# A change to a kernel

A Trainium2 kernel in raw Bass. Each change is traced through the code before it is run; then its result is given, and at the end why.

## The inputs

From the reference program:

~~~python
kernel_name = 'mk_recurrent_d1_jaxref_r8_94d95e'
~~~

The reference program's inputs, by name, type and shape:

~~~text
L0_attn_x: float32 [4, 512, 256]
L0_attn_Wq: float32 [256, 2048]
L0_attn_Wk: float32 [256, 512]
L0_attn_Wv: float32 [256, 512]
L0_attn_Wo: float32 [2048, 256]
L0_ffn_gate_w: float32 [16, 256]
L0_ffn_w_gate_up: float32 [16, 256, 352]
L0_ffn_w_down: float32 [16, 176, 256]
L0_ffn_shared_gate_up: float32 [256, 704]
L0_ffn_shared_down: float32 [352, 256]
~~~

## The kernel

This version passes the check below. Parts that the changes do not touch are left out, as marked.

~~~python
from contextlib import ExitStack
import concourse.bass as bass
from concourse import mybir
F32 = mybir.dt.float32
F16 = mybir.dt.float16
BF16 = mybir.dt.bfloat16
U32 = mybir.dt.uint32
ACT = mybir.ActivationFunctionType
ALU = mybir.AluOpType
AX = mybir.AxisListType
P = 128
B, S, D = 4, 512, 256
KC = D // P
TOK = B * S
NT = TOK // P
QT = S // P
NH, NKV, DH = 16, 4, 128
GH = NH // NKV
NG = B * NKV
E_ROUTED, INTER, TOP_K = 16, 176, 2
E_SHARED = 2
HC = INTER // 2
GU = 2 * INTER
WG, WD = KC * GU, 2 * D
# ... lines 25 to 27 left out
SHARED_W = SHARED_WG + len(SHARED_ROWS) * D
assert SHARED_W <= E_SHARED * WE and len(SHARED_ROWS) <= 4 and SHARED_ROWS[:-1] == [P] * (len(SHARED_ROWS) - 1)
R_TILES = (TOP_K * TOK + E_ROUTED * (P - 1)) // P
E_GROUPS = -(-R_TILES // 4)
TAGS = 4
DX = D + TAGS
# ... lines 34 to 51 left out
PT_UNIT_COLS = [(0, 512), (512, 512), (1024, 256)]
P_AT = [0, 128, 384, 768]
PCOLS = 1280
# ... lines 55 to 63 stand in the diff
ITEMS_LAST = ["v", "o0", "o1", "o2", "o3"]
ITEMS_EPILOGUE = ["o0", "o1", "o2", "o3"]
SCATTER_FROM, LOOP_FROM, LOOP_TO, LATE = 8, 9, 13, NG - 2
# ... lines 67 to 74 stand in the diff
LOGITS_AT = {(1, 0): 0, (3, 0): 1, (4, 0): 2, (4, 3): 3}
class Round:
    def __init__(self, i, kind="loop"):
        self.i, self.kind = i, kind
        self.first, self.last, self.prologue = kind == "first", kind == "last", kind == "prologue"
        self.early = i if isinstance(i, int) and 0 <= i < LOOP_FROM else None
        self.late = kind == "late"
        self.items = {"prologue": ITEMS_PROLOGUE, "epilogue": ITEMS_EPILOGUE, "last": ITEMS_LAST}.get(kind, ITEMS_LOOP)
        if self.early is not None:
            self.items = EARLY_ITEMS[i]
        loop, before_loop = len(ITEMS_LOOP), len(ITEMS_PROLOGUE) + sum(len(m) for m in EARLY_ITEMS)
        if self.prologue:
            start = self.base = 0
        elif self.early is not None:
            start = self.base = len(ITEMS_PROLOGUE) + sum(len(m) for m in EARLY_ITEMS[:i])
# ... lines 90 to 94 left out
    def item(self, name):
        return self.base + self.items.index(name) + 1
    def bank(self, name):
        return (self.odd + self.items.index(name)) % 2
# ... lines 99 to 121 left out
        self.after = like - ROUTED_END - FIRST_PAIR if like >= ROUTED_END else -GROUPS
# ... lines 123 to 151 left out
def build(nc, x, wq, wk, wv, wo, gate_t, w_gate_up, w_down, shared_gu, shared_down, rope, ident, mask, iota, tri, rows, digits, out):
    with ExitStack() as ctx:
        def sb(name, shape, dt):
            return ctx.enter_context(nc.sbuf_tensor(name, shape, dt))
        def sem(name):
# ... lines 157 to 163 stand in the diff
        iota_f = sb("iota_f", [P, R_TILES], F32)
        digit = sb("digit", [P, E_GROUPS + 1], F32)
        digit_b = sb("digit_b", [P, E_GROUPS], BF16)
        tab = sb("tab", [P, 4, S], F32)
        s_sb = sb("s_sb", [P, NT * D], F32)
        row_id = sb("row_id", [P, NT + R_TILES], F32)
        own_slot = row_id[:, NT:]
        row_sb = sb("row_sb", [P, NT * DX], F32)
# ... lines 172 to 178 stand in the diff
        var = sb("var", [P, NT], F32)
# ... lines 180 to 186 stand in the diff
        logit = sb("logit", [P, NT, E_ROUTED], F32)
        top = sb("top", [P, NT, 8], F32)
        topi = sb("topi", [P, NT, 8], U32)
# ... lines 190 to 247 left out
        expert_s = [expert_at.bitcast(F16), expert_at.bitcast(BF16)]
        xT_from = taken[0]
        xT = [split(KC * P) for _ in range(4)]
        xT_all = [arena[:, xT_from + r * KC * P:xT_from + (r + 1) * KC * P].bitcast(BF16) for r in range(4)]
        ys = carve(4 * D, F32).rearrange("p (r d) -> p r d", r=4)
# ... lines 253 to 261 left out
        nmax = sb("nmax", [P, 2, QT], F32)
        waited = sb("waited", [P, 2, len(SCORE_UNITS)], F32)
        rsum = sb("rsum", [P, 2, QT], F32)
        rinv = sb("rinv", [P, 2, QT], F32)
        x_back = stage[:, 0:NT * D].rearrange("p (t d) -> p t d", d=D)
        back = expert_at[:, 0:NT * TOP_K * D].rearrange("p (t k d) -> p t k d", t=NT, k=TOP_K)
        xs_dram = nc.dram_tensor("xs_dram", (R_TILES * P, DX), F32).ap()
        ys_dram = nc.dram_tensor("ys_dram", ((TOP_K * NT + R_TILES) * P, D), F32).ap()
        bank = [ctx.enter_context(nc.psum_tensor(f"bank{n}", [P, 512], F32)) for n in range(8)]
        score_bank, pt_bank, o_bank, misc_bank = bank[0:3], bank[3:5], bank[5], bank[6:8]
        gu_bank, hT_bank, y_bank = bank[0:2], bank[2:4], bank[4:6]
        xnT_bank = bank[6:8]
        x_in, ident_in, const_in, tab_in, gate_in = [sem("x_in0"), sem("x_in1"), sem("x_in2")], sem("ident_in"), sem("const_in"), sem("tab_in"), sem("gate_in")
        stage_in = [sem(f"stage_in{n}") for n in range(NSTG)]
        const_cast, zeroed, filled, fill_out, mask_zero = sem("const_cast"), sem("zeroed"), sem("filled"), sem("fill_out"), sem("mask_zero")
        w_hi, w_lo = sem("w_hi"), sem("w_lo")
        var_ready, rooted = sem("var_ready"), sem("rooted")
        gate_lo, scaled, xn_first, xn_ready, xnT_ps, xnT_hi, xnT_lo = sem("gate_lo"), sem("scaled"), sem("xn_first"), sem("xn_ready"), sem("xnT_ps"), sem("xnT_hi"), sem("xnT_lo")
        rt, topped, rt_shift, rt_exp, rt_sum = sem("rt"), sem("topped"), sem("rt_shift"), sem("rt_exp"), sem("rt_sum")
        indexed, picked, differ, selected, chosen, weighed, tagged = (
            sem("indexed"), sem("picked"), sem("differ"), sem("selected"), sem("chosen"), sem("weighed"), sem("tagged"))
        scanned, ranked, held_ready, over_ready, tiles_known, offset_ready, slotted, to_sum = (
            sem("scanned"), sem("ranked"), sem("held_ready"), sem("over_ready"), sem("tiles_known"), sem("offset_ready"), sem("slotted"), sem("to_sum"))
        copied, placed, slots_out, slot_tagged = sem("copied"), sem("placed"), sem("slots_out"), sem("slot_tagged")
        aggregated, newton, rows_hi, rows_lo, rows_zero, xnT_in = sem("aggregated"), sem("newton"), sem("rows_hi"), sem("rows_lo"), sem("rows_zero"), sem("xnT_in")
        passed_known, meta_read = sem("passed_known"), sem("meta_read")
        slots_ready, tile_known = sem("slots_ready"), sem("tile_known")
        rows_ready, rows_split, scattered, rows_known = sem("rows_ready"), sem("rows_split"), sem("scattered"), sem("rows_known")
        meta_in = sem("meta_in")
        scores, maxed, exped, inverted, normed = sem("scores"), sem("maxed"), sem("exped"), sem("inverted"), sem("normed")
        pt_ps, pt_hi, pt_lo = sem("pt_ps"), sem("pt_hi"), sem("pt_lo")
        pv, o_hi, o_lo = sem("pv"), sem("o_hi"), sem("o_lo")
        misc_ps, misc_free = sem("misc_ps"), sem("misc_free")
        rot_add, rot_hi, rot_lo, v_hi = sem("rot_add"), sem("rot_hi"), sem("rot_lo"), sem("v_hi")
        shared_in, shared_hi, shared_w = sem("shared_in"), sem("shared_hi"), sem("shared_w")
        expert_in = [sem(f"expert_in{n}") for n in range(ERING)]
        expert_hi, expert_low = sem("expert_hi"), sem("expert_low")
        xs_in = [sem(f"xs_in{n}") for n in range(4)]
        ys_out = [sem(f"ys_out{n}") for n in range(4)]
        ys_ready = sem("ys_ready")
        gu_ps, silued, hidden, hT_ps, hT_hi, hT_lo, down_ps, y_done = (
            sem("gu_ps"), sem("silued"), sem("hidden"), sem("hT_ps"), sem("hT_hi"), sem("hT_lo"), sem("down_ps"), sem("y_done"))
        back_in = [sem(f"back_in{n}") for n in range(GROUPS)]
        x_again = sem("x_again")
        pair_sum, ffn_sum, gate_act, gated, summed, stored = sem("pair_sum"), sem("ffn_sum"), sem("gate_act"), sem("gated"), sem("summed"), sem("stored")
        PASSES = ((0, 0), (0, 1), (1, 0))
        W_CHUNKS = ["k", "q0", "v", "q1", "q2", "o0", "q3", "o1", "o2", "o3"]
# ... lines 309 to 318 left out
        X_TILES = (slice(0, QT), slice(QT, 2 * QT), slice(2 * QT, NT))
        LATER = slice(QT, NT)
# ... lines 321 to 323 left out
        def token_tiles(b):
            return slice(b * QT, (b + 1) * QT)
        def row_halves(t):
            return row_t[:, t, 0:D // 2].bitcast(F16), row_t[:, t, D // 2:D].bitcast(BF16)
# ... lines 328 to 352 left out
        def _(sp):
            x_t, x_at = x.rearrange("b (t p) d -> p (b t) d", p=P), xn_t
            def load_weights(n):
# ... lines 356 to 362 left out
                if n >= NSTG:
                    sp.wait_ge(w_lo, n - NSTG + 1)
                sp.dma_start(w_stage(n).rearrange("p (c n) -> p c n", n=host.shape[2]), host).then_inc(stage_in[n % NSTG], 16)
            def load_x(g):
                sp.dma_start(x_at[:, X_TILES[g]], x_t[:, X_TILES[g]]).then_inc(x_in[g], 16)
            load_x(0)
            sp.dma_start(ident_f[:], ident).then_inc(ident_in, 16)
            load_weights(0)
            load_weights(1)
            sp.dma_start(tab[:], rope.rearrange("a p s -> p a s")).then_inc(tab_in, 16)
# ... lines 373 to 375 left out
            for dst, host in ((mask_f, mask), (tri_f, tri), (iota_f[:], iota), (row_id[:], rows), (digit[:], digits)):
                sp.dma_start(dst, host).then_inc(const_in, 16)
# ... lines 378 to 380 left out
            sp.wait_ge(filled, 1)
            xs_tiles = xs_dram.rearrange("(t p) d -> p t d", p=P)
            for c in range(FILLS):
                n = min(FILL_TILES, R_TILES - c * FILL_TILES)
# ... lines 385 to 390 stand in the diff
                    at = SHARED_AT + half * WG + c * GU
                    sp.dma_start(stage[:, at:at + GU].rearrange("p (w n) -> p w n", w=2),
                                 shared_gu[c * P:(c + 1) * P, :].rearrange("p (w n) -> p w n", w=2)[:, :, half * INTER:(half + 1) * INTER]
                                 ).then_inc(shared_in, 16)
            full, at = len(SHARED_ROWS) - 1, SHARED_AT + SHARED_WG
            sp.dma_start(stage[:, at:at + full * D].rearrange("p (c n) -> p c n", c=full),
                         shared_down[0:full * P, :].rearrange("(c p) n -> p c n", p=P)).then_inc(shared_in, 16)
            sp.dma_start(stage[0:SHARED_ROWS[-1], at + full * D:at + (full + 1) * D], shared_down[full * P:, :]).then_inc(shared_in, 16)
            for e in range(E_ROUTED):
                if e == ERING - E_SHARED:
                    sp.wait_ge(shared_w, 2)
                if e >= ERING:
                    sp.wait_ge(expert_low, e - ERING + 1)
                at = e % ERING * WE
                sp.dma_start(stage[:, at:at + WG].rearrange("p (c n) -> p c n", c=KC),
                             w_gate_up[e].rearrange("(c p) n -> p c n", p=P)).then_inc(expert_in[e % ERING], 16)
                sp.dma_start(stage[0:HC, at + WG:at + WE].rearrange("p (c n) -> p c n", c=2),
                             w_down[e].rearrange("(c p) n -> p c n", p=HC)).then_inc(expert_in[e % ERING], 16)
                if e == ERING - 1:
                    sp.wait_ge(scattered, SCATTERED)
                    sp.dma_start(meta[:], xs_tiles[:, :, D:DX]).then_inc(meta_in, 16)
            def load_rows(m, k):
                host = xs_dram[bass.ds(m * P, P), 0:D].bitcast(BF16)
                sp.dma_start_transpose(xT_all[k].rearrange("p (c t) -> p c t", t=P), host).then_inc(xs_in[k], 16)
            sp.wait_ge(misc_free, ATTENTION_ITEMS)
            for m in range(4):
                load_rows(m, m)
            for m in range(4, R_TILES):
                sp.wait_ge(gu_ps, SH_FIRST + m - 3)
                load_rows(m, m % 4)
            sp.wait_ge(expert_low, E_ROUTED)
            sp.dma_start(x_back, x_t).then_inc(x_again, 16)
            sp.wait_ge(down_ps, SH_TILES + R_TILES)
            for n in range(4):
                sp.wait_ge(ys_out[n], 16 * ((R_TILES + 3 - n) // 4))
            ys_t = ys_dram[0:TOP_K * TOK, :].rearrange("(t p k) d -> p t k d", p=P, k=TOP_K)
            for g in range(GROUPS):
                t = slice(g * BACK, (g + 1) * BACK)
                sp.dma_start(back[:, t], ys_t[:, t]).then_inc(back_in[g], 16)
            out_t = out.rearrange("b (t p) d -> p (b t) d", p=P)
            for g in range(GROUPS):
                sp.wait_ge(summed, g + 1)
                t = slice(g * BACK, (g + 1) * BACK)
                sp.dma_start(out_t[:, t], s_sb[:, t.start * D:t.stop * D].rearrange("p (t d) -> p t d", d=D)).then_inc(stored, 16)
            sp.wait_ge(stored, 16 * GROUPS)
        @block.gpsimd
        def _(pool):
            pool.memset(fill[:, 0:D + 2], 0.0).then_inc(zeroed, 1)
            pool.memset(fill[:, D + 2:D + 3], float(TOP_K * TOK - 1))
            pool.memset(fill[:, D + 3:DX], -1.0).then_inc(filled, 1)
            pool.memset(ones_b[:], 1.0).then_inc(zeroed, 1)
            pool.memset(mask_b[:, 0:S - P], 0.0).then_inc(mask_zero, 1)
# ... lines 443 to 447 left out
            pool.wait_ge(xn_first, QT)
            for n in range(W_EARLY):
                weights_lo(n)
            def rotate_sum(name, item):
                buf = ROT_BUF[name]
                pool.wait_ge(misc_free, item)
# ... lines 454 to 474 left out
            def shared_lo(half):
                pool.wait_ge(shared_hi, half + 1)
# ... lines 477 to 484 left out
            def split_lo(b):
                hi, lo = row_halves(token_tiles(b))
                pool.wait_ge(rows_hi, b + 1)
                pool.tensor_tensor(lo, xn_t[:, token_tiles(b), :], hi, ALU.subtract).then_inc(rows_lo, 1)
            def clear_sum(b):
                pool.wait_ge(rows_lo, b + 1)
                pool.memset(s_sb[:, b * QT * D:(b + 1) * QT * D], 0.0).then_inc(rows_zero, 1)
            def refine_roots():
# ... lines 493 to 497 left out
                pool.tensor_tensor(r, inv, inv, ALU.mult).then_inc(newton, 1)
                pool.wait_ge(newton, 1)
                pool.tensor_tensor(r, r, v, ALU.mult).then_inc(newton, 1)
                pool.wait_ge(newton, 2)
                pool.tensor_scalar(r, r, -0.5, 1.5, ALU.mult, ALU.add).then_inc(newton, 1)
                pool.wait_ge(newton, 3)
                pool.tensor_tensor(inv, inv, r, ALU.mult).then_inc(newton, 1)
                pool.wait_ge(newton, 4)
                pool.tensor_tensor(shift[:, LATER], mv[:, LATER, 0], inv, ALU.mult).then_inc(newton, 1)
                pool.wait_ge(newton, 5)
# ... lines 508 to 511 left out
            def tag_slots():
                pool.wait_ge(slots_ready, 1)
                pool.tensor_scalar(row_t[:, :, D + 3], slot_to[:, :, 1], 1.0, None, ALU.add).then_inc(slot_tagged, 1)
# ... lines 515 to 531 left out
            def shift_logits():
                pool.wait_ge(topped, QT)
                pool.tensor_tensor(prob[:], logit[:], top[:, :, 0:1].to_broadcast(TE), ALU.subtract).then_inc(rt_shift, 1)
            def choose():
                pool.wait_ge(indexed, QT)
# ... lines 537 to 554 left out
            def tag():
                pool.wait_ge(rt_sum, 2)
                for n in range(TOP_K):
                    pool.tensor_tensor(row_t[:, :, D + n], weight[:, n, :], zsum[:], ALU.mult)
                pool.tensor_copy(row_t[:, :, D + 2], row_id[:, 0:NT])
# ... lines 560 to 580 left out
            def ahead_of_division(rd, j):
# ... lines 582 to 585 left out
                if (rd.early, j) in WEIGHTS_AT:
                    weights_lo(WEIGHTS_AT[rd.early, j])
                if rd.first and j == 2:
# ... lines 589 to 600 stand in the diff
                    choose()
                if rd.early == 5 and j == 3:
                    select()
# ... lines 604 to 622 left out
            def round_(rd):
                for j in range(GH - 1):
                    if j == 0:
                        rotate_sum("q3", rd.base)
                    elif not rd.last:
                        rotate_sum(f"q{j - 1}", rd.item(f"q{j - 1}"))
                    ahead_of_division(rd, j)
                    divide(rd.head(j + 1), (j + 1) % 2)
                    if j == 2 and not rd.last:
                        rotate_sum("k", rd.item("k"))
                    if j == 0:
                        rotate_lo("q3", rd.i * 5 + 5)
# ... lines 635 to 638 left out
                if not rd.last:
                    rotate_lo("k", rd.rot("k"))
                    rotate_sum("q2", rd.item("q2"))
                    ahead_of_division(rd, GH - 1)
                    divide(rd.head(GH), 0)
                    rotate_lo("q2", rd.rot("q2"))
# ... lines 645 to 657 left out
        def _(act):
            act.dma_start(gate_f[:], gate_t.rearrange("(c p) e -> p c e", p=P)).then_inc(gate_in, 16)
            act.wait_ge(gate_in, 16)
            act.copy(gate_s[0][:], gate_f[:].rearrange("p c e -> p (c e)")).then_inc(const_cast, 1)
            def weights_hi(n):
                act.wait_ge(stage_in[n % NSTG], 16 * (n // NSTG + 1))
                act.copy(w_split(n)[0], w_stage(n)).then_inc(w_hi, 1)
            def normalise(b, half):
                act.wait_ge(scaled, 1)
                for t in range(b * QT + 2 * half, b * QT + 2 * half + 2):
                    ins = act.activation(xn_t[:, t, :], xn_t[:, t, :], ACT.Identity, scale=rstd[:, t:t + 1], bias=shift[:, t:t + 1])
                ins.then_inc(xn_ready, 1)
            def split_hi(b):
                if b == 0:
                    act.wait_ge(xn_first, QT)
                else:
                    act.wait_ge(xn_ready, 2 * b)
# ... lines 675 to 688 stand in the diff
            weights_hi(0)
            weights_hi(1)
            for c in range(KC):
# ... lines 692 to 699 stand in the diff
                act.wait_ge(rot_add, count)
                dst = kT[0] if name == "k" else qT[0][:, int(name[1]) * S:(int(name[1]) + 1) * S]
                act.copy(dst, rot_a[bufs[name]]).then_inc(rot_hi, 1)
            def value_hi(rd):
                act.wait_ge(misc_ps, rd.item("v"))
                act.copy(v_s[0], misc_bank[rd.bank("v")][:]).then_inc(v_hi, 1)
# ... lines 706 to 714 left out
            def probs_hi(h, j, units):
                for u in units:
                    at, cols = PT_UNIT_COLS[u]
                    act.wait_ge(pt_ps, h * 3 + u + 1)
                    act.copy(pT[j % 2][0][:, at:at + cols], pt_bank[(3 * j + u) % 2][:, 0:cols]).then_inc(pt_hi, 1)
            def count_passed():
# ... lines 721 to 723 left out
                act.copy(tile_b[:], tile_e[:]).then_inc(tile_known, 1)
            def slots_in():
                act.wait_ge(slots_ready, 1)
                act.copy(slot_u[:], slot_to[:].rearrange("p t n -> p (t n)")).then_inc(slots_out, 1)
            def output_hi(rd, j):
                act.wait_ge(pv, rd.head(j) + 1)
                act.copy(oT[0][:, o_cols(rd, j)], o_bank[:]).then_inc(o_hi, 1)
            rotate_hi("k", PROLOGUE.rot("k"))
            act.wait_ge(const_in, 16 * 5)
            act.copy(mask_b[:, S - P:S], mask_f).then_inc(const_cast, 1)
            act.copy(tri_b[:], tri_f).then_inc(const_cast, 1)
            act.copy(digit_b[:], digit[:, 0:E_GROUPS]).then_inc(const_cast, 1)
            rotate_hi("q0", PROLOGUE.rot("q0"))
            exponentials(0, 0, (0,))
            rotate_hi("q1", PROLOGUE.rot("q1"))
            exponentials(0, 0, (1, 2))
            rotate_hi("q2", PROLOGUE.rot("q2"), ROT_BUF_PROLOGUE)
            def expert_hi_part(e):
# ... lines 742 to 744 left out
                if e == AHEAD:
                    act.wait_ge(misc_free, ATTENTION_ITEMS)
                for src, hi, lo in expert_parts(e):
                    ins = act.copy(hi, src)
                ins.then_inc(expert_hi, 1)
            def shared_hi_part(half):
                act.wait_ge(shared_in, 16 * (KC * E_SHARED + 2))
# ... lines 752 to 757 stand in the diff
                    if rd.early == 5 and j == 2:
                        act.wait_ge(rt_shift, 1)
                        act.activation(prob[:], prob[:], ACT.Exp).then_inc(rt_exp, 1)
                    if j == 2:
                        output_hi(rd, 0)
                    if j == 0:
# ... lines 764 to 768 left out
                        rotate_hi("q3", rd.i * 5 + 5)
# ... lines 770 to 772 left out
                        probs_hi(rd.head(j), j, (2,))
                        if rd.last:
                            expert_hi_part(0)
# ... lines 776 to 781 stand in the diff
                            rotate_hi(f"q{j - 1}", rd.rot(f"q{j - 1}"))
                        probs_hi(rd.head(j), j, (2,))
                    if (rd.early, j) in WEIGHTS_HI_AT:
# ... lines 785 to 798 stand in the diff
                        count_passed()
                    if rd.late and j == 1:
                        shared_hi_part(1)
                    if rd.last and j == 1:
                        expert_hi_part(1)
                        expert_hi_part(2)
# ... lines 805 to 810 stand in the diff
                output_hi(rd, 2)
                if rd.last:
                    expert_hi_part(4)
                else:
                    exponentials(rd.head(GH), 0)
                    rotate_hi("q2", rd.rot("q2"))
# ... lines 817 to 826 stand in the diff
            with act.Fori(LOOP_FROM, LOOP_TO) as i:
                round_(Round(i))
# ... lines 829 to 834 left out
            def step(st):
# ... lines 836 to 839 left out
                if st.t:
                    act.wait_ge(hT_ps, st.layers(1))
                    for rows_, to, at in hidden_parts(st):
                        ins = act.copy(hT_flat[0][rows_, to], hT_bank[st.parity(1)][rows_, at])
                    ins.then_inc(hT_hi, 1)
                if st.y and st.routed(LAG):
# ... lines 846 to 849 left out
                    act.activation(ys[:, st.ring(4, LAG), :], y_bank[st.parity(LAG)][:, 0:D], ACT.Copy,
                                   scale=tile_w[:, bass.ds(m, 1)]).then_inc(ys_ready, 1)
                if st.like == SH_FIRST - 2:
                    act.wait_ge(meta_read, 4)
                    act.copy(row_u[:], second).then_inc(rows_known, 1)
# ... lines 855 to 858 left out
            def gate(g):
                act.wait_ge(ffn_sum, g + 1)
                cols = slice(g * BACK * D, (g + 1) * BACK * D)
# ... lines 862 to 869 left out
        def _(dve):
# ... lines 871 to 875 left out
            dve.wait_ge(const_cast, 1)
            dve.tensor_tensor(gate_s[1][:], gate_f[:].rearrange("p c e -> p (c e)"), gate_s[0][:], ALU.subtract).then_inc(gate_lo, 1)
            def statistics(b):
                dve.wait_ge(x_in[min(b, 2)], 16)
                for t in range(NT)[token_tiles(b)]:
                    ins = dve.bn_stats(stats[:, t, :], xn_t[:, t, :])
                ins.then_inc(aggregated, 1)
            def aggregates(b):
                dve.wait_ge(aggregated, 2 * b + 1)
                for t in range(NT)[token_tiles(b)]:
                    ins = dve.bn_aggr(mv[:, t, :], stats[:, t, :])
                ins.then_inc(aggregated, 1)
            def first_roots():
                t = token_tiles(0)
                v, r, inv = var[:, t], root[:, t], rstd[:, t]
                dve.wait_ge(aggregated, 2)
# ... lines 892 to 899 left out
            def later_roots():
                dve.wait_ge(aggregated, 2 * QT)
                dve.tensor_scalar(var[:, LATER], mv[:, LATER, 1], EPS, None, ALU.add).then_inc(var_ready, 1)
            def normalise_first():
                for t in range(QT):
                    dve.tensor_scalar(xn_t[:, t, :], xn_t[:, t, :], mv[:, t, 0:1], rstd[:, t:t + 1],
                                      ALU.subtract, ALU.mult).then_inc(xn_first, 1)
            def xnT_lo_part(b, c, ps):
# ... lines 908 to 917 stand in the diff
            normalise_first()
            for c in range(KC):
                xnT_lo_part(0, c, xnT_bank[c][:]).then_inc(xnT_lo, 1)
            def top_values(b):
                for t in range(NT)[token_tiles(b)]:
                    ins = dve.max(top[:, t, :], logit[:, t, :])
                ins.then_inc(topped, 1)
            def top_indices(b):
                dve.wait_ge(topped, b + 1)
                for t in range(NT)[token_tiles(b)]:
# ... lines 928 to 941 left out
            def ranks_out(rd):
                rank_bank = misc_bank[rd.bank("rank")]
                dve.wait_ge(misc_ps, rd.item("rank"))
                dve.wait_ge(indexed, QT)
                dve.wait_ge(fill_out, 16 * FILLS)
                dve.tensor_copy(count, rank_bank[:, NT * E_ROUTED:2 * NT * E_ROUTED].rearrange("p (t e) -> p e t", e=E_ROUTED)).then_inc(copied, 1)
                dve.tensor_copy(slot[:], rank_bank[:, 0:NT * E_ROUTED].rearrange("p (t e) -> p t e", e=E_ROUTED)).then_inc(misc_free, 1)
# ... lines 949 to 967 left out
            def tile_groups(rd):
                dve.wait_ge(misc_ps, rd.item("tile"))
                dve.tensor_copy(group_u[:], misc_bank[rd.bank("tile")][0:1, 0:E_GROUPS]).then_inc(misc_free, 1)
            def rotate_products(name, item, bank_n, freed, inverted_head=None, bufs=ROT_BUF):
                ps, buf = misc_bank[bank_n], bufs[name]
                cos, sin = (2, 3) if name == "k" else (0, 1)
                dve.wait_ge(misc_ps, item)
# ... lines 975 to 977 left out
                half = DH // 2
# ... lines 979 to 981 left out
                dve.tensor_tensor(rot_b[buf][half:DH, :], ps[0:half, :], tab[0:half, sin, :], ALU.mult).then_inc(misc_free, 1)
            def value_lo(rd):
                dve.wait_ge(v_hi, rd.i + 1)
                dve.tensor_tensor(v_s[1], misc_bank[rd.bank("v")][:], v_s[0], ALU.subtract).then_inc(misc_free, 1)
            def row_max(h, par, units=(0, 1, 2)):
                for u in units:
# ... lines 988 to 990 left out
                    for qt, col in unit:
                        n = (qt + 1) * P
                        ins = dve.tensor_tensor_reduce(score_bank[u][:, col:col + n], score_bank[u][:, col:col + n], mask_b[:, S - n:S],
# ... lines 994 to 1008 left out
            def add_projection(rd, q):
                at = ((rd.i - 1) // NKV) * (QT * D) + q * D
                dve.wait_ge(misc_ps, rd.item(f"o{q}"))
                dve.wait_ge(misc_free, rd.item(f"o{q}") - 4)
                dve.tensor_tensor(s_sb[:, bass.ds(at, D)], misc_bank[rd.bank(f"o{q}")][:, 0:D], s_sb[:, bass.ds(at, D)],
                                  ALU.add).then_inc(misc_free, 1)
            def first_rope(name, freed=None, inverted_head=None):
                rotate_products(name, PROLOGUE.item(name), PROLOGUE.bank(name), freed, inverted_head, ROT_BUF_PROLOGUE)
            dve.wait_ge(tab_in, 16)
            def first_sum(name):
                buf = ROT_BUF_PROLOGUE[name]
                dve.wait_ge(misc_free, PROLOGUE.item(name))
                dve.tensor_tensor(rot_a[buf], rot_a[buf], rot_b[buf], ALU.add).then_inc(rot_add, 1)
            for name in ("k", "q0"):
# ... lines 1023 to 1029 stand in the diff
            first_sum("q2")
            def logits(rd, b):
                item = rd.item(f"g{b}")
                dve.wait_ge(misc_ps, item)
                dve.tensor_copy(logit[:, b * QT:(b + 1) * QT, :],
                                misc_bank[rd.bank(f"g{b}")][:, 0:QT * E_ROUTED].rearrange("p (t e) -> p t e", e=E_ROUTED)).then_inc(misc_free, 1)
            def routing(rd, at):
# ... lines 1037 to 1043 left out
                if rd.early in (1, 3, 4) and at in (1, 2):
                    b = LOGITS_AT[rd.early, 0]
                    dve.wait_ge(misc_free, rd.item(f"g{b}"))
                    (top_values, top_indices)[at - 1](b)
                if rd.early == 5 and at == 0:
                    dve.wait_ge(misc_free, rd.base)
# ... lines 1050 to 1064 left out
            def round_(rd):
                i = rd.i
                freed = {"q0": i * 5 + 4, "q1": i * 5 + 5, "k": i * 5 + 3, "q2": i * 5 + 6, "q3": i * 5 + 7}
                if rd.first:
                    freed["q0"], freed["k"] = PROLOGUE.rot("q0"), PROLOGUE.rot("q2")
                def rope(name, inverted_head=None):
                    if not rd.last:
                        rotate_products(name, rd.item(name), rd.bank(name), freed[name], inverted_head)
                    elif inverted_head is not None:
                        invert_sums(*inverted_head)
                for j in range(GH - 1):
                    h, par = rd.head(j + 1), (j + 1) % 2
# ... lines 1077 to 1083 stand in the diff
                            first_rope("q3", PROLOGUE.rot("q1"))
                            probs_lo(rd.head(j), j, (0, 1))
                        routing(rd, 0)
                        rope("q0", (h, par))
# ... lines 1088 to 1092 left out
                    else:
                        probs_lo(rd.head(j), j, (0, 1))
                        rope(("q0", "q1", "k")[j], (h, par))
                        if rd.early == 1 and j == 1:
                            dve.wait_ge(rows_zero, 1)
                        if rd.early == 5 and j == 1:
                            dve.wait_ge(rows_zero, 4)
# ... lines 1100 to 1102 left out
                    if (rd.early, j) in LOGITS_AT:
                        logits(rd, LOGITS_AT[rd.early, j])
                    if rd.early == 6 and j == 0:
# ... lines 1106 to 1112 stand in the diff
                probs_lo(rd.head(3), 3, (0, 1))
                routing(rd, 3)
                if not rd.last:
                    row_max(rd.head(GH), 0)
                output_lo(rd, 2)
                rope("q3", None if rd.last else (rd.head(GH), 0))
# ... lines 1119 to 1134 left out
            for q in range(QT):
                add_projection(EPILOGUE, q)
            def ffn_cols(g):
                return slice(g * BACK * D, (g + 1) * BACK * D)
# ... lines 1139 to 1144 left out
            def add_shared(g):
                t = ffn_rows(g)
                y = y_sb[:, ffn_cols(g)].rearrange("p (t d) -> p t d", d=D)
# ... lines 1148 to 1150 left out
            def finish(g):
                cols = ffn_cols(g)
                if g == 0:
                    dve.wait_ge(misc_free, ATTENTION_ITEMS)
# ... lines 1155 to 1158 left out
                s = s_sb[:, cols].rearrange("p (t d) -> p t d", d=D)
# ... lines 1160 to 1167 left out
            def step(st):
# ... lines 1169 to 1177 left out
                if st.y and not st.routed(LAG):
# ... lines 1179 to 1181 left out
                    dve.tensor_copy(y_sb[:, d * D:(d + 1) * D], y_bank[st.parity(LAG)][:, 0:D]).then_inc(y_done, 1)
                end_parts(st.after)
            ffn_steps(step)
            for n in range(GATED + 2, GROUPS + 3):
# ... lines 1186 to 1202 stand in the diff
                for c in range(KC):
                    ins = pe.transpose(xnT_bank[c][:, q * P:(q + 1) * P], xn_t[:, q, c * P:(c + 1) * P], ident_f[:])
                    if q == QT - 1:
# ... lines 1206 to 1212 stand in the diff
                    at = b * S + q * P
                    for c in range(KC):
                        for n, (a, m) in enumerate(PASSES):
                            ins = pe.matmul(ps[:, q * E_ROUTED:(q + 1) * E_ROUTED], xnT[a][:, c * TOK + at:c * TOK + at + P],
                                            gate_s[m][:, c * E_ROUTED:(c + 1) * E_ROUTED],
                                            start=(c == 0 and n == 0), stop=(c == KC - 1 and n == 2))
                ins.then_inc(misc_ps, 1)
            def rank(rd):
                pe.wait_ge(chosen, 1)
                pe.wait_ge(zeroed, 2)
                pe.wait_ge(misc_free, rd.item("rank") - 2)
                ps, n = misc_bank[rd.bank("rank")], NT * E_ROUTED
# ... lines 1225 to 1231 stand in the diff
                                start=True, stop=True)
                ins.then_inc(misc_ps, 1)
            def project(rd, name):
                i, item, ps = rd.i + 1, rd.item(name), misc_bank[rd.bank(name)]
                b, g = i // NKV, i % NKV
                if not (rd.prologue and item <= 2):
                    pe.wait_ge(misc_free, item - 2)
                tokens = [t[:, bass.ds(b * S, TOK + S)] for t in xnT]
                if name == "k":
                    chunk, w = NKV * DH, [t[:, bass.ds(g * DH, NKV * DH + DH)] for t in wkv_s]
                else:
                    chunk, w = GH * DH, [t[:, bass.ds(g * (KC * GH * DH) + int(name[1]) * DH, GH * DH + DH)] for t in wq_s]
                for c in range(KC):
                    for n, (a, m) in enumerate(PASSES):
                        ins = pe.matmul(ps[:], w[a][:, c * chunk:c * chunk + DH], tokens[m][:, c * TOK:c * TOK + S],
                                        start=(c == 0 and n == 0), stop=(c == KC - 1 and n == 2))
                ins.then_inc(misc_ps, 1)
            def project_values(rd):
                i, item, ps = rd.i, rd.item("v"), misc_bank[rd.bank("v")]
                b, g = i // NKV, i % NKV
                pe.wait_ge(misc_free, item - 2)
                chunk = NKV * DH
                tokens = [t[:, bass.ds(b * S, TOK + S)] for t in xnT]
                w = [t[:, bass.ds(KC * chunk + g * DH, chunk + DH)] for t in wkv_s]
                for q in range(QT):
                    for c in range(KC):
                        for n, (a, m) in enumerate(PASSES):
                            ins = pe.matmul(ps[:, q * DH:(q + 1) * DH], tokens[a][:, c * TOK + q * P:c * TOK + (q + 1) * P],
                                            w[m][:, c * chunk:c * chunk + DH],
                                            start=(c == 0 and n == 0), stop=(c == KC - 1 and n == 2))
                ins.then_inc(misc_ps, 1)
            def score(h, j, queries, keys, reuse):
# ... lines 1264 to 1266 left out
                for u, unit in enumerate(SCORE_UNITS):
# ... lines 1268 to 1275 left out
            def transpose_probs(h, j, units, first):
                for u in units:
# ... lines 1278 to 1281 left out
                    for kt, col in PT_UNITS[u]:
                        for qt in range(kt, QT):
                            ins = pe.transpose(pt_bank[(3 * j + u) % 2][:, col + (qt - kt) * P:col + (qt - kt + 1) * P],
                                               probs[j % 2][:, P_AT[qt] + kt * P:P_AT[qt] + (kt + 1) * P], ident_f[:])
                    ins.then_inc(pt_ps, 1)
            def weigh_values(rd, j):
                h = rd.head(j)
                if j == 0:
                    pe.wait_ge(misc_free, rd.item("v"))
                if j > 0 or not rd.first:
                    pe.wait_ge(o_lo, h)
                for kt in (0, 1, 3, 2):
                    n_q = (QT - kt) * P
                    if kt != 3:
                        pe.wait_ge(pt_lo, h * 3 + kt + 1)
                    for n, (a, m) in enumerate(PASSES):
                        ins = pe.matmul(o_bank[:, kt * P:S], v_s[a][:, kt * DH:(kt + 1) * DH], pT[j % 2][m][:, PT_AT[kt]:PT_AT[kt] + n_q],
                                        start=(kt == 0 and n == 0), stop=(kt == 2 and n == 2))
                ins.then_inc(pv, 1)
            def project_out(rd, q):
                i, item, ps = rd.i - 1, rd.item(f"o{q}"), misc_bank[rd.bank(f"o{q}")]
                pe.wait_ge(o_lo, rd.i * GH - 1 if rd is EPILOGUE else rd.i * GH)
                pe.wait_ge(misc_free, item - 2)
                heads = [t[:, bass.ds((i % 2) * (GH * S), GH * S)] for t in oT]
                w = [t[:, bass.ds((i % NKV) * (GH * D), GH * D)] for t in wo_s]
                for j in range(GH):
                    if rd is EPILOGUE and j == GH - 1:
                        pe.wait_ge(o_lo, rd.i * GH)
                    for n, (a, m) in enumerate(PASSES):
                        ins = pe.matmul(ps[:, 0:D], heads[a][:, j * S + q * P:j * S + (q + 1) * P], w[m][:, j * D:(j + 1) * D],
                                        start=(j == 0 and n == 0), stop=(j == GH - 1 and n == 2))
                ins.then_inc(misc_ps, 1)
            pe.wait_ge(w_lo, 1)
            pe.wait_ge(xnT_lo, KC)
            project(PROLOGUE, "k")
            pe.wait_ge(w_lo, W_URGENT)
# ... lines 1318 to 1324 stand in the diff
                queries = [rd.i * 5 + n for n in (1, PROLOGUE.rot("q1") if rd.first else 2, 4, 5)]
                for j in range(GH - 1):
                    h = rd.head(j)
                    score(h + 1, j + 1, queries[j + 1], None, True)
                    if j == 0:
                        if rd.first:
                            pe.wait_ge(w_lo, W_FIRST)
                        if not rd.last:
                            project(rd, "q0")
# ... lines 1334 to 1338 left out
                    else:
                        transpose_probs(h, j, (0, 1), rd.first)
                        if not rd.last:
                            project(rd, ("q0", "q1", "k")[j])
                        if not rd.first:
# ... lines 1344 to 1351 stand in the diff
                        rank(rd)
                if not rd.last:
                    project(rd, "q2")
# ... lines 1355 to 1358 left out
                if not rd.last:
                    score(rd.head(GH), 0, rd.rot("q0"), rd.rot("k"), True)
                    project(rd, "q3")
# ... lines 1362 to 1367 left out
                    group_tiles(rd)
            round_(Round(0, "first"))
# ... lines 1370 to 1378 stand in the diff
            round_(Round(LOOP_TO))
            round_(Round(LATE, "late"))
            round_(Round(NG - 1, "last"))
            weigh_values(EPILOGUE, -1)
            for q in range(QT):
# ... lines 1384 to 1387 left out
            def weights(st, back=0):
                if st.routed(back):
# ... lines 1390 to 1392 left out
                    return [w[:, bass.ds(e * (2 * WE) + n * WE, WE)] for n, w in enumerate(expert_s)]
                return shared_s
            def step(st):
                n = st.n
                if st.like == SH_FIRST:
                    pe.wait_ge(misc_free, TILES_KNOWN)
                if st.ring(GROUP) == 0 and st.routed():
                    load_experts(st)
                if st.gu:
# ... lines 1402 to 1411 left out
                    else:
                        tokens, chunk = [w[:, st.tile() * P:TOK + (st.tile() + 1) * P] for w in xnT], TOK
                    w, half = weights(st), 0 if st.routed() else st.place() % E_SHARED
# ... lines 1415 to 1450 left out
def kernel(**inputs):
# ... lines 1452 to 1455 left out
    half = DH // 2
# ... lines 1457 to 1488 left out
~~~

## The check

Each version is built for the chip and then run in the instruction-level simulator with its race detector on. The run must end, and the outputs must be finite and agree with the reference within bounds. A version can fail by a data race, a semaphore race, a deadlock, NaN or inf, wrong values, a read of memory that it has not written, or a refusal by the build. The simulator fills memory that was never written with NaN and refuses most reads of bytes that still belong to an earlier tile.

## Change 1, to the kernel above

~~~diff
--- before.py
+++ after.py
@@ -55,9 +55,8 @@
 ITEMS_PROLOGUE = ["k", "q0", "q1", "q2", "q3"]
 ITEMS_FIRST = ["q0", "v", "q1", "k", "q2", "q3"]
 ITEMS_G0 = ["q0", "v", "g0", "q1", "o0", "k", "o1", "q2", "o2", "q3", "o3"]
-ITEMS_X1 = ["q0", "v", "q1", "o0", "x10", "k", "o1", "x11", "q2", "o2", "q3", "o3"]
-ITEMS_X2 = ["q0", "v", "g1", "q1", "o0", "x20", "k", "o1", "x21", "q2", "o2", "q3", "o3"]
-ITEMS_X3 = ["q0", "v", "g2", "q1", "o0", "x30", "k", "o1", "x31", "q2", "o2", "q3", "o3", "g3"]
+ITEMS_G1 = ["q0", "v", "g1", "q1", "o0", "k", "o1", "q2", "o2", "q3", "o3"]
+ITEMS_G23 = ["q0", "v", "g2", "q1", "o0", "k", "o1", "q2", "o2", "q3", "o3", "g3"]
 ITEMS_RANK = ["q0", "v", "rank", "q1", "o0", "k", "o1", "q2", "o2", "q3", "o3"]
 ITEMS_TILE = ["q0", "v", "q1", "o0", "k", "o1", "q2", "o2", "q3", "o3", "tile"]
 ITEMS_LOOP = ["q0", "v", "q1", "o0", "k", "o1", "q2", "o2", "q3", "o3"]
@@ -67,8 +66,9 @@
 ROT = ["q0", "q1", "k", "q2", "q3"]
 ROT_BUF = {"q0": 0, "q1": 1, "q2": 0, "k": 2, "q3": 1}
 ROT_BUF_PROLOGUE = {**ROT_BUF, "q2": 2}
-EARLY_ITEMS = [ITEMS_FIRST, ITEMS_G0, ITEMS_X1, ITEMS_X2, ITEMS_X3, ITEMS_LOOP, ITEMS_RANK, ITEMS_LOOP, ITEMS_TILE]
-X_BATCH = {2: 1, 3: 2, 4: 3}
+EARLY_ITEMS = [ITEMS_FIRST, ITEMS_G0, ITEMS_LOOP, ITEMS_G1, ITEMS_G23, ITEMS_LOOP, ITEMS_RANK, ITEMS_LOOP, ITEMS_TILE]
+NORMALISE_AT = {(1, 2): (1, 0), (1, 3): (1, 1), (2, 2): (2, 0), (2, 3): (2, 1), (3, 2): (3, 0), (3, 3): (3, 1)}
+SPLIT_AT = {2: 1, 3: 2, 4: 3}
 WEIGHTS_AT = {(0, 1): 4, (0, 3): 5, (1, 1): 6, (1, 3): 7, (2, 3): 8, (3, 3): 9}
 WEIGHTS_HI_AT = {(0, 0): 4, (0, 1): 5, (0, 3): 6, (1, 0): 7, (1, 1): 8, (3, 0): 9}
 WEIGHTS_BY = [4, 6, 8, 9, 10, 10, 10, 10, 10]
@@ -157,7 +157,6 @@
             return ctx.enter_context(nc.semaphore(name))
         ident_f = sb("ident_f", [P, P], F32)
         ident_b = sb("ident_b", [P, P], BF16)
-        ident_h = sb("ident_h", [P, P], F16)
         mask_b = sb("mask_b", [P, S], BF16)
         tri_b = sb("tri_b", [P, P], BF16)
         ones_b = sb("ones_b", [P, P], BF16)
@@ -172,7 +171,9 @@
         row_t = row_sb[:].rearrange("p (t d) -> p t d", d=DX)
         y_sb = row_sb[:, 0:NT * D]
         xn_t = s_sb[:].rearrange("p (t d) -> p t d", d=D)
-        xnT = [sb("xnT_hi", [P, KC * TOK], F16), sb("xnT_lo", [P, KC * TOK], BF16)]
+        xnT_both = sb("xnT_both", [P, 2 * KC * TOK], BF16)
+        xnT = [xnT_both[:, 0:KC * TOK].bitcast(F16), xnT_both[:, KC * TOK:]]
+        xnT_tiles = xnT_both[:].rearrange("p (c t) -> p c t", t=TOK)
         stats = sb("stats", [P, NT, 6], F32)
         mv = sb("mv", [P, NT, 2], F32)
         rstd = sb("rstd", [P, NT], F32)
@@ -180,7 +181,6 @@
         root = sb("root", [P, NT], F32)
         shift = root
         power = sb("power", [P, NT], F32)
-        x_seen = sb("x_seen", [P, 1], F32)
         warm = sb("warm", [P, 1], F32)
         gate_f = sb("gate_f", [P, KC, E_ROUTED], F32)
         gate_s = [sb("gate_hi", [P, KC * E_ROUTED], F16), sb("gate_lo", [P, KC * E_ROUTED], BF16)]
@@ -385,6 +385,10 @@
                 sp.dma_start(xs_tiles[:, c * FILL_TILES:c * FILL_TILES + n], fill_rows[:, 0:n]).then_inc(fill_out, 16)
             for n in range(N_CHUNKS - 2, N_CHUNKS):
                 load_weights(n)
+            for b in range(1, B):
+                sp.wait_ge(rows_lo, b + 1)
+                for t in range(NT)[token_tiles(b)]:
+                    sp.dma_start_transpose(xnT_tiles[:, :, t * P:(t + 1) * P], row_t[:, t, 0:D].bitcast(BF16)).then_inc(xnT_in, 16)
             sp.wait_ge(w_lo, N_CHUNKS)
             for half in range(E_SHARED):
                 for c in range(KC):
@@ -589,12 +593,12 @@
                     split_lo(0)
                 if rd.early == 1 and j == 0:
                     clear_sum(0)
-                if rd.early == 1 and j == 2:
+                if rd.early == 1 and j == 1:
                     refine_roots()
-                if rd.early in X_BATCH and j == 1:
-                    split_lo(X_BATCH[rd.early])
-                if rd.early in X_BATCH and j == 2:
-                    clear_sum(X_BATCH[rd.early])
+                if rd.early in SPLIT_AT and j == 1:
+                    split_lo(SPLIT_AT[rd.early])
+                if rd.early in SPLIT_AT and j == 2:
+                    clear_sum(SPLIT_AT[rd.early])
                 if rd.early == 5 and j == 1:
                     shift_logits()
                 if rd.early == 5 and j == 2:
@@ -675,14 +679,6 @@
                 act.copy(row_halves(token_tiles(b))[0], xn_t[:, token_tiles(b), :]).then_inc(rows_hi, 1)
             def xnT_hi_part(b, c, ps):
                 act.copy(xnT[0][:, c * TOK + b * S:c * TOK + (b + 1) * S], ps).then_inc(xnT_hi, 1)
-            def x_item_in(rd, c):
-                b = X_BATCH[rd.early]
-                name = f"x{b}{c}"
-                at = c * TOK + b * S
-                ps = misc_bank[rd.bank(name)][:]
-                act.wait_ge(misc_ps, rd.item(name))
-                act.copy(xnT[0][:, at:at + S], ps.bitcast(F16)[:, 0:S])
-                act.copy(xnT[1][:, at:at + S], ps.bitcast(BF16)[:, S:2 * S]).then_inc(xnT_in, 1)
             act.wait_ge(var_ready, 1)
             act.activation(root[:, token_tiles(0)], var[:, token_tiles(0)], ACT.Sqrt).then_inc(rooted, 1)
             act.activation(warm[:], gate_f[:, 0, 0:1], ACT.Exp, scale=0.0)
@@ -692,8 +688,6 @@
                 act.wait_ge(xnT_ps, c + 1)
                 xnT_hi_part(0, c, xnT_bank[c][:])
             act.wait_ge(ident_in, 16)
-            act.copy(ident_h[:], ident_f[:])
-            act.copy(ident_b[:], ident_f[:]).then_inc(const_cast, 1)
             weights_hi(2)
             weights_hi(3)
             def rotate_hi(name, count, bufs=ROT_BUF):
@@ -752,6 +746,11 @@
                 for rows_, to, at in shared_parts(half):
                     ins = act.copy(shared_s[0][rows_, to], stage[rows_, at])
                 ins.then_inc(shared_hi, 1)
+            def rows_ahead(rd, j):
+                if (rd.early, j) in NORMALISE_AT:
+                    normalise(*NORMALISE_AT[rd.early, j])
+                if rd.early in SPLIT_AT and j == 1:
+                    split_hi(SPLIT_AT[rd.early])
             def round_(rd):
                 for j in range(GH - 1):
                     h, par = rd.head(j + 1), (j + 1) % 2
@@ -776,6 +775,7 @@
                         if rd.late:
                             shared_hi_part(0)
                     else:
+                        rows_ahead(rd, j)
                         probs_hi(rd.head(j), j, (0, 1))
                         exponentials(h, par)
                         if not rd.last:
@@ -785,14 +785,6 @@
                         weights_hi(WEIGHTS_HI_AT[rd.early, j])
                     if rd.first and j == 2:
                         split_hi(0)
-                    if rd.early == 1 and j == 2:
-                        normalise(1, 0)
-                    if rd.early == 2 and j == 0:
-                        split_hi(1)
-                    if rd.early in X_BATCH and j > 0:
-                        x_item_in(rd, j - 1)
-                    if rd.early in (2, 3) and j > 0:
-                        normalise(rd.early, j - 1)
                     if rd.early == SCATTER_FROM and j == 0:
                         slots_in()
                     if rd.early == SCATTER_FROM and j == 2:
@@ -805,6 +797,7 @@
                     if rd.last and j == 2:
                         expert_hi_part(3)
                 output_hi(rd, 1)
+                rows_ahead(rd, 3)
                 if not rd.last:
                     rotate_hi("k", rd.rot("k"))
                 probs_hi(rd.head(3), 3, (0, 1))
@@ -817,10 +810,6 @@
                 probs_hi(rd.head(3), 3, (2,))
                 if (rd.early, 3) in WEIGHTS_HI_AT:
                     weights_hi(WEIGHTS_HI_AT[rd.early, 3])
-                if rd.early == 1:
-                    normalise(1, 1)
-                if rd.early in (2, 3):
-                    split_hi(rd.early)
             round_(Round(0, "first"))
             for n in range(1, LOOP_FROM):
                 round_(Round(n))
@@ -908,10 +897,6 @@
                 at = c * TOK + b * S
                 dve.wait_ge(xnT_hi, b * KC + c + 1)
                 return dve.tensor_tensor(xnT[1][:, at:at + S], ps, xnT[0][:, at:at + S], ALU.subtract)
-            def free_x(rd, c):
-                if rd.early in X_BATCH:
-                    dve.wait_ge(xnT_in, KC * (X_BATCH[rd.early] - 1) + c + 1)
-                    dve.memset(x_seen[:], 0.0).then_inc(misc_free, 1)
             statistics(0)
             aggregates(0)
             first_roots()
@@ -1023,7 +1008,7 @@
                 first_rope(name)
                 first_sum(name)
             first_rope("q1")
-            dve.wait_ge(const_cast, 4)
+            dve.wait_ge(const_cast, 2)
             dve.wait_ge(mask_zero, 1)
             row_max(0, 0)
             first_rope("q2", PROLOGUE.rot("k"), (0, 0))
@@ -1077,7 +1062,6 @@
                     if j == 2:
                         routing(rd, 1)
                         output_lo(rd, 0)
-                        free_x(rd, 0)
                     row_max(h, par)
                     if j == 0:
                         if rd.first:
@@ -1106,7 +1090,6 @@
                         ranks_out(rd)
                 routing(rd, 2)
                 output_lo(rd, 1)
-                free_x(rd, 1)
                 rope("q2")
                 if not rd.first:
                     add_projection(rd, 2)
@@ -1186,17 +1169,6 @@
                 end_parts(n)
         @block.tensor
         def _(pe):
-            def transpose_x_item(rd, c):
-                b = X_BATCH[rd.early]
-                name = f"x{b}{c}"
-                ps = misc_bank[rd.bank(name)][:]
-                pe.wait_ge(rows_lo, b + 1)
-                pe.wait_ge(misc_free, rd.item(name) - 2)
-                for half, out in enumerate((ps.bitcast(F16), ps.bitcast(BF16))):
-                    for q in range(QT):
-                        ins = pe.transpose(out[:, half * S + q * P:half * S + (q + 1) * P],
-                                           row_halves(b * QT + q)[half][:, c * P:(c + 1) * P], (ident_h, ident_b)[half][:])
-                ins.then_inc(misc_ps, 1)
             pe.wait_ge(ident_in, 16)
             for q in range(QT):
                 pe.wait_ge(xn_first, q + 1)
@@ -1206,7 +1178,8 @@
                         ins.then_inc(xnT_ps, 1)
             def router(rd, b):
                 pe.wait_ge(gate_lo, 1)
-                pe.wait_ge(xnT_in, KC * b)
+                if b > 0:
+                    pe.wait_ge(xnT_in, 16 * QT * b)
                 pe.wait_ge(misc_free, rd.item(f"g{b}") - 2)
                 ps = misc_bank[rd.bank(f"g{b}")]
                 for q in range(QT):
@@ -1225,7 +1198,7 @@
                 pe.matmul(ps[:, 0:n], tri_b[:], sel_b[:], start=True, stop=True)
                 pe.matmul(ps[:, n:2 * n], ones_b[:], sel_b[:], start=True, stop=True).then_inc(misc_ps, 1)
             def group_tiles(rd):
-                pe.wait_ge(const_cast, 5)
+                pe.wait_ge(const_cast, 4)
                 pe.wait_ge(tile_known, 2)
                 pe.wait_ge(misc_free, rd.item("tile") - 2)
                 ins = pe.matmul(misc_bank[rd.bank("tile")][0:1, 0:E_GROUPS], tile_b[0:R_TILES, :], digit_b[0:R_TILES, :],
@@ -1318,7 +1291,7 @@
             project(PROLOGUE, "q0")
             project(PROLOGUE, "q1")
             project(PROLOGUE, "q2")
-            pe.wait_ge(const_cast, 4)
+            pe.wait_ge(const_cast, 3)
             score(0, 0, PROLOGUE.rot("q0"), PROLOGUE.rot("k"), False)
             project(PROLOGUE, "q3")
             def round_(rd):
@@ -1344,8 +1317,6 @@
                             project_out(rd, j - 1)
                         transpose_probs(h, j, (2,), rd.first)
                         weigh_values(rd, j - 1)
-                    if rd.early in X_BATCH and j > 0:
-                        transpose_x_item(rd, j - 1)
                     if (rd.early, j) in LOGITS_AT:
                         router(rd, LOGITS_AT[rd.early, j])
                     if rd.early == 6 and j == 0:
@@ -1370,9 +1341,7 @@
             for n in range(1, LOOP_FROM):
                 pe.wait_ge(w_lo, WEIGHTS_BY[n])
                 if n == NKV - 1:
-                    pe.wait_ge(xnT_in, KC)
-                if n == 2 * NKV - 1:
-                    pe.wait_ge(xnT_in, KC * (B - 1))
+                    pe.wait_ge(xnT_in, 16 * QT)
                 round_(Round(n))
             with pe.Fori(LOOP_FROM, LOOP_TO) as i:
                 round_(Round(i))
~~~

### Trace

1. Hunks in order.
 - Item lists: x10..x31 leave; ITEMS_G1 and ITEMS_G23 replace X2 and X3. NORMALISE_AT and SPLIT_AT are new.
 - `ident_h` is dropped. `xnT` becomes two views of one BF16 tensor `xnT_both`, with `xnT_tiles` as a third view. `x_seen` is dropped.
 - SP gains twelve `dma_start_transpose` calls, waiting on `rows_lo` and incrementing `xnT_in` by 16.
 - Pool: `refine_roots` moves to (1,1); splits and clears are keyed by SPLIT_AT.
 - ACT: `x_item_in` and the ident casts go; `rows_ahead` comes.
 - DVE: `free_x` goes; the `const_cast` wait goes 4 to 2.
 - PE: `transpose_x_item` goes; `const_cast` waits go 5 to 4 and 4 to 3; `xnT_in` waits become multiples of 64, and the wait before round 7 goes.

2. `const_cast` counts. ACT now increments at gate_s (1), mask_b (2), tri_b (3), digit_b (4). DVE `row_max` needs mask_b: wait 2, plus `mask_zero`. PE waits 3 before `score(0, 0, ...)`, which covers tri_b for the later `rank`. `group_tiles` waits 4 for digit_b. All are consistent. `ident_b` is now never written in the printed lines, and no printed line still reads it; unprinted readers cannot be judged.

3. Item counts and bank parity. Round lengths were 6,11,12,13,14,10,11,10,11 and are now 6,11,10,11,12,10,11,10,11. Rounds 2, 3 and 4 each lose two, so the parity of every base is kept. Each removed item had one PE producer (`misc_ps`), and one DVE increment (`free_x`), and both are removed. `g1` stays after `v` at (3,0), `g2` at (4,0), `g3` last at (4,3). The counts close.

4. Layout of the transposes. A row holds 128 F32 words of F16 halves (256 values), then 128 words of BF16 halves (256 values): 512 two-byte elements. `xnT_tiles` is [128, 4, 2048]; c = 0,1 are the hi chunks and c = 2,3 the lo chunks. That matches `xnT[0]` in the first 4096 columns and `xnT[1]` in the rest. Destination columns t*128 start at multiples of 256 bytes within the tensor. The window `bass.ds(b * S, TOK + S)` at b = 3 ends at 1536 + 2560 = 4096, in bounds.

5. Legality. The Trainium skill's page on DMA restricts the transpose to HWDGE issue, a two-byte dtype, partitions in multiples of 16, an SBUF destination and 32-byte SBUF alignment. SP is HWDGE, dtype and 128 partitions fit. The source row starts at t * 260 * 4 = t * 1040 bytes; 1040 is 32.5 * 32, so odd t (5, 7, 9...) start 16 bytes off a 32-byte line, relative to the tensor. Does the rule bind the source too? The table does not say which side, and the check of the builder is not printed. This stays a real but unproven risk of refusal.

6. Other transpose streams. `load_rows` is also issued from SP, hence the same stream. No second transposing stream is printed.

7. Data order around the rows. `normalise(1,0)` at (1,2) and `(1,1)` at (1,3) give `xn_ready` 2; `split_hi(1)` at (2,1) waits 2. `split_lo(1)` waits `rows_hi` 2 and gives `rows_lo` 2, and SP waits `rows_lo >= 2`. For the last batch: normalise at (3,2),(3,3), split at (4,1), SP waits 4. `clear_sum(b)` touches `s_sb`, which the DMA does not read. `tag` writes columns D and up, outside the DMA source. The chain has a producer before every consumer.

8. Deadlock? SP blocks on `rows_lo` with weight chunks 8 and 9 already issued, so `w_lo` can reach 10. Shared weights are loaded afterwards but first needed in the late round. PE before round 3 waits 64, supplied by (2,1); `router(2)` waits 128, supplied by (3,1); `router(3)` at (4,3) waits 192, supplied by (4,1). `refine_roots` is earlier, and its first waits are left out; the printed part shows no cycle. The removed wait before round 7 is covered by `router(3)`, which waits for all 192 in round 4.

9. One semaphore for three batches: can a partial wait be met by a later batch? The Trainium skill's DMA page says that DMAs in flight sharing one semaphore can fill a count early, since completion is spread over engines and is not FIFO per issuer. SP has no wait on `xnT_in` between batches; only `rows_lo` separates them.

10. Wait 64 before round 3. Batch 2 issues only after `rows_lo` 3, from `split_hi(2)` at ACT (3,1). ACT first passes `probs_hi(rd.head(j), j, (2,))` of j = 0, which waits `pt_ps` from PE's round 3 transposes, and those follow PE's wait for 64. So batch 2 cannot contribute to that wait; here the order holds.

11. Wait 128 in `router(2)` at PE (4,0). Nothing earlier on PE waits for 128. Batch 3 needs `split_hi(3)` at ACT (4,1), where `rows_ahead(rd, j)` is the first call in the branch, reached once `probs_hi` of (4,0) unit 2 saw `pt_ps`. On PE the router call stands after the branch for j = 0; the exact j = 0 transpose lines are left out, but `if (rd.early, j) in LOGITS_AT` follows them.

12. Does Pool order it instead? Pool at (4,1) runs `rotate_sum("q0", rd.item("q0"))`, waiting `misc_free` for q0 only, an item ahead of `v` and `g2`. Then `split_lo(3)` runs, giving `rows_lo` 4, and SP issues batch 3. Neither ACT nor Pool waits for `g2`. So batch 3's increments are unordered with PE's wait for 128.

13. Consequence. With batch 2 at, say, 64 + 60 and early engine completions of batch 3 adding 4, the wait for 128 passes while a batch 2 tile is still landing. In time batch 2 was issued a round earlier and would normally have landed, so the values would likely be right; the ordering is still absent. The printed kernel elsewhere splits such streams (`x_in`, `xs_in`, `back_in`) or waits for the total (`stored`, `fill_out`).

14. Weighing. Layout, counts, banks and the dependency chain close. The unordered wait of 128 on `xnT_in` is the most definite fault, and a detector that judges order would be expected to report it as a semaphore race. Source alignment of the SBUF transposes is second, as a build refusal, and would come first if the builder checks it.

Verdict before the run: it fails with a semaphore race (chance of passing: 36 in 100).

### Result

The version failed with a semaphore race.

~~~text
SemaphoreRace: SP (I-92) increments semaphore 158:xnT_in from 128 to 144 and is not ordered after PE (I-6605)'s wait for it >= 128, which can be met by SP (I-87) (incremented it to 80), SP (I-88) (incremented it to 96), SP (I-89) (incremented it to 112), SP (I-90) (incremented it to 128) and also by SP (I-88) (incremented it to 96), SP (I-89) (incremented it to 112), SP (I-90) (incremented it to 128) and this update: on hardware the wait may pass after either.
~~~

## Trying a fix

Steps 9 to 13 found it: I-87 to I-90 are batch 2, taking `xnT_in` to 128; I-92 begins batch 3, unordered with `router(2)`'s wait, I-6605. SP must wait for the earlier batches' full count before issuing the next, which needs no new semaphore.

~~~diff
--- before.py
+++ after.py
@@ -388,4 +388,5 @@
             for b in range(1, B):
                 sp.wait_ge(rows_lo, b + 1)
+                sp.wait_ge(xnT_in, 16 * QT * (b - 1))
                 for t in range(NT)[token_tiles(b)]:
                     sp.dma_start_transpose(xnT_tiles[:, :, t * P:(t + 1) * P], row_t[:, t, 0:D].bitcast(BF16)).then_inc(xnT_in, 16)
~~~

Batch 3 now follows all eight increments that make 128, and batch 2 follows the four that make 64, so neither can stand in for a counted one. SP waits only for its own issued transposes, so no cycle arises; for b = 1 the wait is for 0, as the passing version's `router` had. The message came from an instruction trace, so the build likely accepted the transposes. A race or wrong values hidden until now remain the main risk. Chance of passing: 84 in 100.

The patched version passed the check.

The run confirms the cause and its cure; the patched version was not run on a chip. Batch 3 is now issued only after the increments that the wait for 128 counts. SP gives up overlapping batch 3's transposes with batch 2's, and its later DMAs queue behind that wait. The wait before batch 2 goes beyond the message, since step 10 already finds that order; no run tested it alone.

## Why change 1 failed

The rule behind the message: an increment ordered neither after a wait nor after the increments it counts must not be able to meet it. Before the change, ACT's own `.then_inc(xnT_in, 1)` came from an engine whose queue the Trainium skill's PSUM page calls strict FIFO. A chip could be harmed: the DMA page cited in step 9 reports stale reads in one test program on trn2 in which two DMAs in flight shared one semaphore.

The trace in hindsight. Steps 9, 11 and 12 decided it, and they hold. Step 11 rested partly on left-out j = 0 lines, and said so. Step 13's "the values would likely be right" is a guess that no run settles.

Step 5's doubt over source alignment is settled for the check: the patched version keeps the same transposes, with rows that start at `t * 1040` bytes, and passed. That settles nothing on a chip. The pass also supports steps 2, 3, 7 and 8, since the patch only adds a wait on SP before each batch.

To carry over. When several DMAs complete on one semaphore, as when they replace a compute engine's increments, check for each partial-count wait that the next DMAs are issued either after that wait has passed or after the increments it counts have all arrived (one of the two is enough); otherwise make the issuer wait for the earlier batches' full count, or give each batch its own semaphore and wait for its full total.
